# A change to a kernel

A Trainium2 kernel in raw Bass. Each change is traced through the code before it is run; then its result is given, and at the end why.

## The inputs

From the reference program:

~~~python
kernel_name = 'mk_gnn_resnorm_d2_gnn_r32_b10e23'
~~~

The reference program's inputs, by name, type and shape:

~~~text
x: float32 [3125, 256]
src: int32 [50000]
dst: int32 [50000]
edge_attr_64: float32 [50000, 64]
edge_weight: float32 [50000]
L0_gnn_kernel: float32 [256, 256]
L0_gnn_bias: float32 [256]
L1_gnn_eW1: float32 [576, 512]
L1_gnn_eb1: float32 [512]
L1_gnn_eW2: float32 [512, 256]
L1_gnn_eb2: float32 [256]
L1_gnn_nW1: float32 [512, 512]
L1_gnn_nb1: float32 [512]
L1_gnn_nW2: float32 [512, 256]
L1_gnn_nb2: float32 [256]
L1_gnn_ln_gamma: float32 [256]
L1_gnn_ln_beta: float32 [256]
~~~

## The kernel

This version passes the check below. Parts that the changes do not touch are left out, as marked.

~~~python
from contextlib import ExitStack
import concourse.bass as bass
from concourse import mybir
F32 = mybir.dt.float32
BF16 = mybir.dt.bfloat16
I32 = mybir.dt.int32
ALU = mybir.AluOpType
ACT = mybir.ActivationFunctionType
AX = mybir.AxisListType
P = 128
W = 64
SW = 32
TPI = 8
HT = TPI // 2
GPI = TPI // 2
TABLES = 3
GT = 2
D = 256
HID = 512
EA = 64
BPI = 5
NPI = BPI * P
EPS = 1e-5
FAR = 1 << 20
def build(nc, a, out, n_nodes, n_tiles):
    NG = n_tiles // 2
    NB = -(-n_nodes // NPI) * BPI
    NP = NB * P
    NK = NP // W
    NW = -(-n_nodes // SW)
    NWN = -(-n_nodes // W)
    QT = n_tiles // 4
    QA = 64
    TA = 4 * QA
    NGAT = 22
# ... lines 36 to 42 stand in the diff
    sum_of = [t // 2 for t in range(TA)] + [TA // 2 + t - TA for t in range(TA, n_tiles)]
    sum_tiles = [[t for t in range(n_tiles) if sum_of[t] == k] for k in range(sum_of[-1] + 1)]
    NS = len(sum_tiles)
    NBW = len(win_tiles)
    octet_tiles = [[t for k in range(4 * o, 4 * o + 4) for t in sum_tiles[k]] for o in range(NS // 4)]
    sum_pos = [0] * n_tiles
    octet_end, sums_at, evac_at, turn_at, add_at = [], {}, {}, {}, {}
    n_sums = 0
    for o, tiles in enumerate(octet_tiles):
        rounds = len(sum_tiles[4 * o])
        for r in range(rounds):
            for k in range(4 * o, 4 * o + 4):
                sum_pos[sum_tiles[k][r]] = n_sums
                n_sums += 1
            sums_at.setdefault(sum_tiles[4 * o + 3][r] + 1, []).append((o, r))
        octet_end.append(n_sums)
        last = tiles[-1]
        evac_at.setdefault(last + 2, []).append(o)
# ... lines 61 to 67 stand in the diff
    DSTART = 8
    ZF = 5
    ZV = 13
    FILL = 2
    CONST_STEPS = 11
    DM = 768
    dense_tiles = [[t, t + 1] for t in range(0, DP, 2)] + [[t] for t in range(DP, ND)]
    dense_of = [g for g, ts in enumerate(dense_tiles) for _ in ts]
    widths = [(0, 64, 10), (64, 96, 12), (96, DP, 16), (DP, 160, 12), (160, ND, 13)]
    dense_w = [next(w for lo, hi, w in widths if lo <= ts[0] < hi) for ts in dense_tiles]
    KC = NB * 16
    TR = NP + P
    NI = NB // BPI
    xk_d = nc.dram_tensor("xk_scratch", (NP, D), F32, kind="Internal").ap()
    table = [nc.dram_tensor(f"table{r}_scratch", (TR, D), F32, kind="Internal").ap() for r in range(TABLES)]
    A_d = nc.dram_tensor("A_scratch", (NP, HID), F32, kind="Internal").ap()
    B_d = nc.dram_tensor("B_scratch", (NP, HID), F32, kind="Internal").ap()
    deg_d = nc.dram_tensor("deg_scratch", (1, NP), F32, kind="Internal").ap()
    xk_f = xk_d.rearrange("n c -> (n c)")
    B_f = B_d.rearrange("n c -> (n c)")
    ctx = ExitStack()
    with ctx:
        def sb(c, name, shape, dt=F32):
            return c.enter_context(nc.sbuf_tensor(name, shape, dt))
        def pb(c, name, shape, dt=F32):
            return c.enter_context(nc.psum_tensor(name, shape, dt))
        def sem(name):
            return ctx.enter_context(nc.semaphore(name))
        def sems(name, n):
            return [sem(f"{name}{i}") for i in range(n)]
        def over_tiles(eng, body):
            body(0, True, False)
            with eng.Fori(1, n_tiles // TPI - 1) as i:
                body(eng.snap(i * TPI), False, False)
            body(n_tiles - TPI, False, True)
        def ahead(work, t, g, start, end):
# ... lines 104 to 122 left out
        iota = sb(ctx, "iota", [P, W])
        pid = sb(ctx, "pid", [P, 1])
        ident = sb(ctx, "ident", [P, P])
        dst_c = sb(ctx, "dst_c", [P, n_tiles])
        sci = sb(ctx, "sci", [P, n_tiles], I32)
        many_i = sb(ctx, "many_i", [P, 1], I32)
# ... lines 129 to 135 stand in the diff
        f_w = sem("f_w")
        f_gb = sem("f_gb")
        n_w = sem("n_w")
        wab = sb(ctx, "wab", [P, 4, HID])
        wa, wb = wab[:, 0:2, :], wab[:, 2:4, :]
        aggd = sb(ctx, "aggd", [P, NB, D])
        M = sb(ctx, "M", [P, NB, DM])
        flat = M.rearrange("p h c -> p (h c)")
        PARTS = 2 * TABLES * BPI * D
        sumT = flat[:, 0:4 * NP].rearrange("p (q n) -> p q n", q=4)
        h = flat[:, 4 * NP:4 * NP + NB * D].rearrange("p (b c) -> p b c", c=D)
        first_layer = ExitStack()
        bias = sb(first_layer, "bias", [P, D])
        base_i = sb(first_layer, "base_i", [P, NG], I32)
# ... lines 150 to 179 left out
        s_xst = sems("s_xst", BPI)
        def message_tables(dve, s_tab, first_pass):
            seq = [0]
            def step(ins):
                seq[0] += 1
# ... lines 185 to 195 stand in the diff
            dve.scalar_tensor_tensor(pack[:, 0:TA // 4], mbase[:, 2:TA:4], 4096.0, mbase[:, 0:TA:4], ALU.mult, ALU.add)
            step(dve.scalar_tensor_tensor(pack[:, TA // 4:NS // 2], mbase[:, TA + 1:n_tiles:2], 4096.0, mbase[:, TA:n_tiles:2],
                                          ALU.mult, ALU.add))
            step(dve.tensor_copy(pack_i[:, :], pack[:, :]))
            return seq[0]
# ... lines 201 to 222 left out
        def window_tables(dve, s_tab, more):
# ... lines 224 to 228 left out
            step(dve.tensor_scalar(base[:, :], base[:, :], float(W), None, ALU.add))
# ... lines 230 to 253 left out
        def neighbour_fast():
            st = ExitStack()
            with st:
# ... lines 257 to 288 left out
                win = sb(st, "win_q", [P, 2, D])
# ... lines 290 to 296 left out
                pick = sb(st, "pick_q", [P, 2, P])
# ... lines 298 to 303 left out
                ps_p = pb(st, "ps_p_q", [P, 512])
# ... lines 305 to 307 left out
                with nc.Block() as block:
                    xt = M[:, ZV:NB, :].rearrange("p h d -> p (h d)")[:, 0:NI * 2 * NPI].rearrange("p (i c n) -> p i c n", c=2, n=NPI)
                    @block.sync
                    def _(sp):
# ... lines 312 to 315 left out
                        sp.dma_start(chk[:, :, :], a["dst_row"].rearrange("o (p g e) -> (o p) g e", g=4, e=P)).then_inc(s_chk, 16)
# ... lines 317 to 323 left out
                        def rows(k):
# ... lines 325 to 327 left out
                            sp.dma_start(srow[:, k % 2, :, :], a["src_row"][:, t * P:(t + 4) * P].rearrange("o (j e) -> o j e", e=P)
                                         .broadcast_to([P, 4, P])).then_inc(q_srow[k % 2], 16)
# ... lines 330 to 334 left out
                        for k in range(NQD):
# ... lines 336 to 338 left out
                            for j in range(4):
                                g = sum_tiles[sum_of[t + j]][0]
                                at = sp.snap(sp.value_load(mbase_i[0:1, g:g + 1], min_val=0, max_val=NP - W) * D)
                                if k >= 2:
                                    sp.wait_ge(q_msg, k - 1)
                                sp.dma_start(win[j * SW:(j + 1) * SW, k % 2, :],
                                             xk_f[bass.ds(at, SW * D)].rearrange("(n c) -> n c", c=D)).then_inc(q_win[k % 2], 16)
                            if k == 1:
                                sp.dma_start(xkd[:, :, :], xk_d[0:DM, :].rearrange("(k p) c -> p k c", p=P)).then_inc(d_xk, 16)
                            if k == DEG_END + 5:
                                sp.wait_ge(s_deg, 2)
                                sp.dma_start(deg_d.rearrange("o (k r) -> (o k) r", r=W), degr[:, :]).then_inc(s_chk, 16)
                            if k == NQD - 1:
                                sp.wait_ge(s_chk, 32)
                            if k in (12, 15):
                                c = (k - 12) // 3
                                sp.dma_start(wa[:, c, :], a["eW1"][c * P:(c + 1) * P, :]).then_inc(n_w, 16)
                            if k in (18, 21):
                                c = (k - 18) // 3
                                sp.dma_start(wb[:, c, :], a["eW1"][D + c * P:D + (c + 1) * P, :]).then_inc(n_w, 16)
                    @block.vector
                    def _(dve):
# ... lines 361 to 403 left out
                        dve.tensor_reduce(bad[:, :], odd[:, :, :].rearrange("p a b -> p (a b)"), AX.X, ALU.add).then_inc(s_bad, 1)
# ... lines 405 to 436 left out
                        def digits(b):
# ... lines 438 to 442 left out
                            dve.tensor_tensor(hihot[:, b % 2, :, :], iotab[:, None, 0:NK].broadcast_to([P, DB, NK]),
                                              hi[:, cols][:, :, None].broadcast_to([P, DB, NK]), ALU.is_equal).then_inc(s_digit, 1)
                        def degrees(z):
                            dve.wait_ge(s_cnt, NDB + z)
                            if z == 0:
                                dve.tensor_copy(degc[:, :], ps_g[0:W, 0:NK]).then_inc(s_deg, 1)
                            else:
                                dve.tensor_copy(degr[:, :], ps_g[0:NK, W:2 * W]).then_inc(s_deg, 1)
# ... lines 451 to 453 left out
                        def onehots(k, j):
                            r, t = k % 2, ND + 4 * k
                            if j == 0:
# ... lines 457 to 465 left out
                                dve.tensor_tensor(hot[:, r, :, :], one[:, r, :, :],
                                                  w_c[:, t:t + 4][:, :, None].broadcast_to([P, 4, SW]), ALU.mult).then_inc(q_hot, 1)
                            dve.scalar_tensor_tensor(junk[:, j, :], srow[:, r, j, :], src_c[:, t + j:t + j + 1], tri[:, :], ALU.is_equal,
                                                     ALU.mult, accum_out=dup[:, r, j:j + 1]).then_inc(q_dup, 1)
                        def indices(k):
                            r, s, t = k % 2, 4 * (k % IQ), ND + 4 * k
                            dve.wait_ge(q_dup, 4 * k + 4)
                            dve.scalar_tensor_tensor(jump[:, r, :], dup[:, r, :], 1.0, spare_c[:, t:t + 4], ALU.min,
                                                     ALU.mult).then_inc(q_jump, 1)
# ... lines 475 to 478 left out
                            dve.tensor_tensor(idx[:, s:s + 4], jump[:, r, :], src_c[:, t:t + 4], ALU.add).then_inc(q_idx, 1)
                        def key_rows(t):
# ... lines 481 to 483 left out
                            dve.tensor_scalar(kr[:, t % 4, 0:n], iotaK[:, 0:n], key[:, t:t + 1], w_c[:, t:t + 1],
                                              ALU.is_equal, ALU.mult).then_inc(d_kr, 1)
                        def to_m(g):
                            n, first = dense_w[g], dense_tiles[g][0]
                            at = dve.value_load(mbase_i[0:1, first:first + 1], min_val=0, max_val=NP - W)
                            at = nc.s_assert_within(at, 0, DM - n, skip_runtime_bounds_check_because="checked with the windows in the setup")
# ... lines 490 to 492 left out
                            else:
                                dve.wait_ge(s_m, NB - ZV + 1)
# ... lines 495 to 497 left out
                            dve.tensor_tensor(cols, ps_k[:, g % 2, 0:NB * n].rearrange("p (h n) -> p h n", n=n), cols,
                                              ALU.add).then_inc(d_add, 1)
                        def block_sum(h):
# ... lines 501 to 505 left out
                            dve.tensor_tensor(aggd[:, h, :], ps_g[:, 0:D], bias[:, :], ALU.add).then_inc(d_aggc, 1)
# ... lines 507 to 526 left out
                    def _(act):
                        act.dma_start(bias[:, :], a["b0"].broadcast_to([P, D])).then_inc(s_bias, 16)
                        act.wait_ge(s_zero, 1)
                        zeros = M[:, 0:ZF, :].rearrange("p h c -> p (h c)")[:, 0:FW]
                        def fill(r):
                            act.dma_start(table[r].rearrange("(p a n) c -> p a (n c)", p=P, a=FILL),
                                          zeros[:, None, :].broadcast_to([P, FILL, FW])).then_inc(s_tables[r], 16)
# ... lines 534 to 544 left out
                        def square(t):
                            if t >= 4:
                                act.wait_ge(d_lw, t - 3)
                            act.activation(sq[:, t % 4, :], iotaK[:, 0:P], ACT.Square, bias=nlo[:, t:t + 1]).then_inc(d_sq, 1)
                        def low(t):
# ... lines 550 to 552 left out
                            act.activation(lw[:, t % 4, :], sq[:, t % 4, :], ACT.Relu, bias=1.0, scale=-1.0).then_inc(d_lw, 1)
                        def picked(k):
                            act.wait_ge(q_pick, k + 1)
                            if k >= 2:
                                act.wait_ge(q_msg, k - 1)
                            act.copy(pick[:, k % 2, :], ps_p[:, 0:P]).then_inc(q_pickc, 1)
# ... lines 559 to 589 left out
                    def _(pe):
# ... lines 591 to 601 left out
                        pe.matmul(ps_p[:, 0:1], ones[0:QT, :], bad[:, :], start=True, stop=True).then_inc(s_count, 1)
# ... lines 603 to 632 left out
                        def products(k):
# ... lines 634 to 637 left out
                            else:
                                pe.wait_ge(s_xcp, NB)
# ... lines 640 to 661 left out
                        for s in range(-4, 4 * NQD + 8):
# ... lines 663 to 673 left out
                            if j == 3 and k == DEG_END:
                                pe.wait_ge(s_deg, 1)
                                pe.transpose(ps_g[0:NK, W:2 * W], degc[:, :], ident[0:W, 0:W]).then_inc(s_cnt, 1)
# ... lines 677 to 679 left out
                    def _(pool):
# ... lines 681 to 686 left out
                        for i in range(4 * NQD):
# ... lines 688 to 695 left out
                            pool.indirect_dma_start(table[table_of[i]][:, :], bass.IndirectOffsetOnAxis(ap=idx[:, i % (4 * IQ):i % (4 * IQ) + 1], axis=0),
                                                    msg[:, s, :], None, compute_op=ALU.add).then_inc(q_add[s], 16)
# ... lines 698 to 703 left out
        def neighbour_pass():
            st = ExitStack()
            with st:
                srow = sb(st, "srow_n", [P, TPI, P], I32)
                win = sb(st, "win_n", [P, GPI, D])
# ... lines 709 to 715 left out
                pick = sb(st, "pick_n", [P, TPI, P])
                msg = sb(st, "msg_n", [P, TPI, D])
                ps_p = pb(st, "ps_p_n", [P, 2, HT * P])
                ps_m = pb(st, "ps_m_n", [P, TPI // 2, 2 * D])
                NTAB = 3
                with nc.Block() as block:
                    @block.sync
                    def _(sp):
                        sp.wait_ge(c_tab, NTAB)
                        def body(t, start, end):
                            for hh in range(2):
                                if not start:
                                    sp.wait_ge(c_dup, t + HT * hh + HT - TPI)
                                sp.dma_start(srow[:, HT * hh:HT * hh + HT, :],
                                             a["src_row"][:, bass.ds(t * P + HT * hh * P, HT * P)]
                                             .rearrange("o (j e) -> o j e", e=P).broadcast_to([P, HT, P])).then_inc(c_srow[hh], 16)
                                for g in (2 * hh, 2 * hh + 1):
                                    at = sp.snap(sp.value_load(base_i[0:1, bass.ds(t // 2 + g, 1)], min_val=0, max_val=NP - W) * D)
                                    if not start:
                                        sp.wait_ge(c_msg, t + 2 * g + 2 - TPI)
                                    sp.dma_start(win[0:W, g, :], xk_f[bass.ds(at, W * D)].rearrange("(n c) -> n c", c=D)).then_inc(c_win[g], 16)
                        over_tiles(sp, body)
                    @block.vector
                    def _(dve):
# ... lines 740 to 743 left out
                        dve.memset(whot[:, :, W:P], 0.0).then_inc(c_zero, 1)
                        window_tables(dve, c_tab, more)
                        def body(t, start, end):
                            for hh in range(2):
                                dve.wait_ge(c_srow[hh], t * 2 + 16)
                                for j in range(HT * hh, HT * hh + HT):
                                    at = bass.ds(t + j, 1)
# ... lines 751 to 755 left out
                                    dve.scalar_tensor_tensor(junk[:, j, :], srow[:, j, :], src_c[:, at], tri[:, :], ALU.is_equal,
                                                             ALU.mult, accum_out=dup[:, j:j + 1]).then_inc(c_dup, 1)
# ... lines 758 to 760 left out
                                dve.scalar_tensor_tensor(jump[:, js], dup[:, js], 1.0, spare_c[:, cols], ALU.min,
                                                         ALU.mult).then_inc(c_tab, 1)
# ... lines 763 to 766 left out
                                dve.tensor_tensor(idx[:, js], jump[:, js], src_c[:, cols], ALU.add).then_inc(c_idx, HT)
# ... lines 768 to 791 left out
                    def _(act):
                        def body(t, start, end):
                            for hh in range(2):
# ... lines 795 to 797 left out
                                act.copy(pick[:, HT * hh:HT * hh + HT, :],
                                         ps_p[:, hh, :].rearrange("p (j e) -> p j e", e=P)).then_inc(c_pickc, HT)
# ... lines 800 to 808 left out
                    def _(pool):
                        def body(t, start, end):
                            for j in range(TPI):
# ... lines 812 to 822 left out
                                pool.indirect_dma_start(table[j % GT][:, :], bass.IndirectOffsetOnAxis(ap=idx[:, j:j + 1], axis=0),
                                                        msg[:, j, :], None, compute_op=ALU.add).then_inc(c_add[j], 16)
                        pool.memset(win[W:P, :, :], 0.0).then_inc(c_zero, 1)
# ... lines 826 to 843 left out
        def over_windows(one_pass, which, first, windows):
            again = nc.values_load(many_i[0:1, 0:1], min_val=0, max_val=1)
            with nc.If(again > 0):
                with nc.Fori(first, windows) as _w:
# ... lines 848 to 860 left out
        n_ab = sem("n_ab")
        n_ev = sem("n_ev")
        NR = 6
        n_st = sems("n_st", NR)
        parts = []
        for n in (1, 2, 3, 4, 5, 5, 5):
# ... lines 867 to 879 stand in the diff
        nw1 = wts[:, 0:4, :]
        w2 = wts[:, 4:6, :].rearrange("p a (b n) -> p (a b) n", n=D)
        nw2 = wts[:, 6:8, :].rearrange("p a (b n) -> p (a b) n", n=D)
        eb2 = sb(ctx, "eb2", [P, 2])
        nb1 = sb(ctx, "nb1", [P, 4])
        gam = sb(ctx, "gam", [P, D])
        bet = sb(ctx, "bet", [P, D])
        nb2 = sb(ctx, "nb2", [P, D])
        gathers = ExitStack()
        gatA = sb(gathers, "gatA", [P, NGAT - 4, HID])
        def gat(t):
            i = t % NGAT
            return gatA[:, i, :] if i < NGAT - 4 else wab[:, i - NGAT + 4, :]
        m_tab = sem("m_tab")
        m_wc = sem("m_wc")
        m_ea = sems("m_ea", NQ)
        m_drow = sems("m_drow", ND_Q)
        m_win = sems("m_win", 8)
        m_gat = sems("m_gat", NGAT)
        m_sq = sem("m_sq")
        m_pick = sem("m_pick")
        m_hot = sem("m_hot")
        m_prod = sem("m_prod")
        m_join = sem("m_join")
        m_relu = sem("m_relu")
        m_sum = sem("m_sum")
        m_ev = sem("m_ev")
        m_tr = sem("m_tr")
        m_add = sem("m_add")
        MT = 3
        def message_sum(first_pass):
# ... lines 911 to 919 stand in the diff
                stats = sb(st, "stats_m" + tag, [P, 2, BPI, 6])
                mv = sb(st, "mv_m" + tag, [P, 2, BPI, 2])
                vare = sb(st, "vare_m" + tag, [P, 2, BPI])
                rstd = sb(st, "rstd_m" + tag, [P, 2, BPI])
                shift = sb(st, "shift_m" + tag, [P, 2, BPI])
                sst = sb(st, "sst_m" + tag, [P, HID])
                ps_p = pb(st, "ps_p_m" + tag, [P, PB, HID])
                ps_s = pb(st, "ps_s_m" + tag, [P, 2, HID])
                with nc.Block() as block:
                    @block.sync
                    def _(sp):
                        def chunk(c):
                            u, n = parts[c]
                            rows = slice(u * P, (u + n) * P)
                            if c >= 2:
                                sp.wait_ge(n_acc, c - 1)
                            for r in range(TABLES):
                                sp.dma_start(part[:, c % 2, r, 0:n, :], table[r][rows, :].rearrange("(s p) c -> p s c", p=P)
# ... lines 938 to 961 stand in the diff
                                c = part_of[b]
                                if z == "A" and b == parts[c][0] and 2 <= c < NPC - 3:
                                    chunk(c + 3)
                                if z == "B" and b == 2:
                                    edge_weights()
                                    for k in range(NQ):
                                        if k < ND_Q:
                                            dst_rows(k)
                                        features(k)
                                sp.wait_ge(n_ev, i + 1)
                                sp.dma_start((A_d if z == "A" else B_d)[b * P:(b + 1) * P, :], ring[:, i % NR, :]).then_inc(n_st[i % NR], 16)
                            for r in range(NR):
                                sp.wait_ge(n_st[r], stored["B"][r])
                        else:
                            edge_weights()
                            for k in range(NQ):
                                if k < ND_Q:
                                    dst_rows(k)
                                features(k)
                            sp.wait_ge(m_tab, MT)
                        for k in range(QT):
# ... lines 983 to 995 stand in the diff
                                c = (k - 40) // 10
                                sp.dma_start(nw1[:, c, :], a["nW1"][c * P:(c + 1) * P, :]).then_inc(f_w, 16)
                            if first_pass and k in (45, 55):
                                c = 2 * ((k - 45) // 10)
                                sp.dma_start(w2[:, c:c + 2, :], a["eW2"][c * P:(c + 2) * P, :].rearrange("(c p) n -> p c n", p=P)).then_inc(f_w, 16)
                            if first_pass and k in (65, 75):
                                c = 2 * ((k - 65) // 10)
                                sp.dma_start(nw2[:, c:c + 2, :], a["nW2"][c * P:(c + 2) * P, :].rearrange("(c p) n -> p c n", p=P)).then_inc(f_w, 16)
                            if first_pass and k == 80:
                                sp.dma_start(eb2[:, :], a["eb2_col"]).then_inc(f_w, 16)
                                sp.dma_start(nb1[:, :], a["nb1_col"]).then_inc(f_w, 16)
                                sp.dma_start(gam[:, :], a["gamma"].broadcast_to([P, D])).then_inc(f_gb, 16)
                                sp.dma_start(bet[:, :], a["beta"].broadcast_to([P, D])).then_inc(f_gb, 16)
                                sp.dma_start(nb2[:, :], a["nb2"].broadcast_to([P, D])).then_inc(f_gb, 16)
                    @block.gpsimd
                    def _(pool):
                        if first_pass:
                            for c, (u, n) in enumerate(parts):
# ... lines 1014 to 1017 left out
                            for r in range(NR):
                                pool.wait_ge(n_st[r], stored["A"][r])
                        for t in range(n_tiles):
                            if first_pass and t == NGAT - 4:
                                pool.wait_ge(n_ab, 2 * NB)
                            if t >= NGAT:
                                pool.wait_ge(m_sum, sum_pos[t - NGAT] + 1)
                            pool.indirect_dma_start(gat(t), None, A_d[:, :],
                                                    bass.IndirectOffsetOnAxis(ap=sci[:, t:t + 1], axis=0)).then_inc(m_gat[t % NGAT], 16)
                    @block.vector
                    def _(dve):
# ... lines 1029 to 1033 left out
                        def sums(c):
# ... lines 1035 to 1039 left out
                            step(dve.tensor_tensor(part[:, i, 0, 0:n, :], part[:, i, 0, 0:n, :], aggd[:, u:u + n, :], ALU.add))
                            dve.scalar_tensor_tensor(h[:, u:u + n, :], part[:, i, 0, 0:n, :], 0.0, h[:, u:u + n, :], ALU.max,
                                                     ALU.add).then_inc(n_acc, 1)
                        def spread(c):
# ... lines 1044 to 1054 left out
                            dve.tensor_scalar(vare[:, i, 0:n], mv[:, i, 0:n, 1], EPS, None, ALU.add).then_inc(n_var, 1)
                        def offset(c):
# ... lines 1057 to 1061 left out
                            dve.scalar_tensor_tensor(shift[:, i, 0:n], mv[:, i, 0:n, 0], -1.0, rstd[:, i, 0:n], ALU.mult,
                                                     ALU.mult).then_inc(n_nm, 1)
                        if first_pass:
# ... lines 1065 to 1068 left out
                                if c + 1 < NPC:
                                    sums(c + 1)
                                offset(c)
                                if c + 1 < NPC:
                                    spread(c + 1)
                            dve.wait_ge(n_acc, NPC)
# ... lines 1075 to 1082 stand in the diff
                                dve.wait_ge(m_sum, max(sum_pos[t - 4 * NQ:t + 4 - 4 * NQ]) + 1)
                            dve.tensor_tensor(hot[:, q:q + 4, :], iota[:, None, 0:SW].broadcast_to([P, 4, SW]),
                                              relS[:, t:t + 4][:, :, None].broadcast_to([P, 4, SW]), ALU.is_equal).then_inc(m_hot, 4)
# ... lines 1086 to 1092 stand in the diff
                            for z in range(2):
                                at[k + z] = dve.snap(nc.s_assert_within(
                                    (v >> 12) if z else (v & 4095), 0, NP - W,
                                    skip_runtime_bounds_check_because="mbase is kept within the nodes by message_tables"))
                        def add(k):
# ... lines 1098 to 1101 left out
                            cols = sumT[:, :, bass.ds(at.pop(k), SW)]
                            dve.tensor_tensor(cols, ps_s[:, o % 2, :].rearrange("p (q n) -> p q n", n=P)[:, :, j * SW:(j + 1) * SW],
                                              cols, ALU.add).then_inc(m_add, 1)
                        hots(0)
                        hots(4)
                        for s in range(n_tiles):
# ... lines 1108 to 1110 left out
                            for k in add_at.get(s, []):
                                if k % 2 == 0:
                                    columns(k)
                                add(k)
                        for s in sorted(add_at):
                            if s >= n_tiles:
                                for k in add_at[s]:
                                    if k % 2 == 0:
                                        columns(k)
                                    add(k)
                    @block.scalar
                    def _(act):
                        def norm(b):
# ... lines 1124 to 1126 left out
                            act.activation(h[:, b, :], h[:, b, :], ACT.Identity, bias=shift[:, i, z:z + 1],
                                           scale=rstd[:, i, z:z + 1]).then_inc(n_h, 1)
# ... lines 1129 to 1131 left out
                        def evacuated(i):
                            act.wait_ge(n_ab, i + 1)
                            if i >= NR:
                                act.wait_ge(n_st[i % NR], 16 * (i // NR))
                            act.copy(ring[:, i % NR, :], ps_p[:, i % PB, :]).then_inc(n_ev, 1)
                        if first_pass:
# ... lines 1138 to 1163 stand in the diff
                        def evac(o):
                            act.wait_ge(m_sum, octet_end[o])
# ... lines 1166 to 1182 stand in the diff
                    def _(pe):
                        def transposes(b):
                            pe.wait_ge(n_h, b + 1)
                            if b >= 2:
                                pe.wait_ge(n_tc, b - 1)
# ... lines 1188 to 1190 left out
                        def heads(i):
                            z, b = ab_ops[i]
                            if z == "A":
                                pe.wait_ge(n_tc, b + 1)
                            if i >= PB:
                                pe.wait_ge(n_ev, i - PB + 1)
                            for c in range(2):
                                mm = pe.matmul(ps_p[:, i % PB, :], aggd[:, b, c * P:(c + 1) * P], (wa if z == "A" else wb)[:, c, :],
                                               start=c == 0, stop=c == 1)
                            mm.then_inc(n_ab, 1)
                        if first_pass:
                            pe.wait_ge(n_w, 64)
                            transposes(0)
                            for i, (z, b) in enumerate(ab_ops):
                                if z == "A" and b + 1 < NB:
# ... lines 1206 to 1224 stand in the diff
                                pe.wait_ge(m_add, 4 * (o - 1))
                            pe.wait_ge(m_hot, ts[-1] // 4 * 4 + 4)
                            pe.wait_ge(m_relu, ts[-1] + 1)
                            for j, t in enumerate(ts):
                                pe.matmul(ps_s[j * SW:(j + 1) * SW, o % 2, :], hot[:, t % (4 * NQ), :], gat(t),
                                          start=r == 0, stop=r == len(sum_tiles[4 * o]) - 1).then_inc(m_sum, 1)
                        def turns(o):
                            pe.wait_ge(m_ev, o + 1)
# ... lines 1233 to 1245 stand in the diff
        over_windows(lambda: message_sum(False), [m_tab, m_wc, *m_ea, *m_drow, *m_win, *m_gat, m_sq, m_pick, m_hot, m_prod, m_join,
                                   m_relu, m_sum, m_ev, m_tr, m_add], 1, NW)
        gathers.close()
        f_h = s_xt[0:2]
        XST = 16
# ... lines 1251 to 1264 left out
        chunks = [(c, min(CH, NB - c)) for c in range(0, NB, CH)]
        NC = len(chunks)
        st = ExitStack()
        with st:
# ... lines 1269 to 1281 left out
            with nc.Block() as block:
                @block.sync
                def _(sp):
                    for c, (u, n) in enumerate(chunks):
# ... lines 1286 to 1288 left out
                        sp.dma_start(deg[:, i, 0:n * P], deg_d[:, u * P:(u + n) * P].broadcast_to([P, n * P])).then_inc(f_h[i], 16)
# ... lines 1290 to 1330 left out
                def _(act):
                    act.wait_ge(f_w, 160)
                    for c, (u, n) in enumerate(chunks):
                        for m in range(4):
# ... lines 1335 to 1337 left out
                            act.activation(uT[:, c % 2, m, 0:n * P], ps_z[:, m, 0:n * P], ACT.Relu, bias=nb1[:, m:m + 1]).then_inc(f_u, 1)
                @block.vector
                def _(dve):
                    dve.wait_ge(f_gb, 48)
                    def from_agg(c):
# ... lines 1343 to 1347 left out
                        for f in range(2):
                            dve.wait_ge(f_g, 2 * c + f + 1)
                            dve.scalar_tensor_tensor(aT[:, i, f, 0:n * P], deg[:, i, 0:n * P], eb2[:, f:f + 1],
                                                     ps_f[:, f, 0:n * P], ALU.mult, ALU.add).then_inc(f_a, 1)
                    def from_y(c):
                        u, n = chunks[c]
                        dve.wait_ge(f_hb, 2 * c + 2)
                        for s in range(n):
                            dve.wait_ge(f_o, u + s + 1)
                            dve.tensor_tensor(y[:, c % 2, s, :], ps_o[:, (u + s) % 2, 0:D], h[:, u + s, :], ALU.add).then_inc(f_y, 1)
                    def norm(c, z):
# ... lines 1359 to 1367 left out
                        dve.tensor_scalar(vare[:, 0:n], mv[:, 0:n, 1], EPS, None, ALU.add).then_inc(f_var, 1)
# ... lines 1369 to 1399 left out
                def _(pool):
                    pool.wait_ge(f_gb, 48)
                    def addends(c):
# ... lines 1403 to 1406 left out
                        pool.tensor_tensor(hbeta[:, i, 0:n, :], h[:, u:u + n, :], bet[:, None, :].broadcast_to([P, n, D]),
                                           ALU.add).then_inc(f_hb, 1)
                        pool.wait_ge(f_hb, 2 * c + 1)
                        pool.tensor_tensor(h[:, u:u + n, :], h[:, u:u + n, :], nb2[:, None, :].broadcast_to([P, n, D]),
                                           ALU.add).then_inc(f_hb, 1)
# ... lines 1412 to 1441 left out
def kernel(x, src, dst, edge_attr_64, edge_weight, L0_gnn_kernel, L0_gnn_bias, L1_gnn_eW1, L1_gnn_eb1, L1_gnn_eW2,
# ... lines 1443 to 1449 left out
    NP = -(-nodes // NPI) * NPI
# ... lines 1451 to 1483 left out
~~~

## The check

Each version is built for the chip and then run in the instruction-level simulator with its race detector on. The run must end, and the outputs must be finite and agree with the reference within bounds. A version can fail by a data race, a semaphore race, a deadlock, NaN or inf, wrong values, a read of memory that it has not written, or a refusal by the build. The simulator fills memory that was never written with NaN and refuses most reads of bytes that still belong to an earlier tile.

## Change 1, to the kernel above

~~~diff
--- before.py
+++ after.py
@@ -36,7 +36,6 @@
     ND_Q = 2
     IQ = 6
     NQ = 4
-    LEAD = 8
     PB = 6
     win_of = [t // 4 for t in range(TA)] + [QA + (t - TA) // 2 for t in range(TA, n_tiles)]
     win_tiles = [[t for t in range(n_tiles) if win_of[t] == b] for b in range(win_of[-1] + 1)]
@@ -61,7 +60,6 @@
         turn_at.setdefault(last + 3, []).append(o)
         for j in range(4):
             add_at.setdefault(last + 3 + j, []).append(4 * o + j)
-    start_at = {w[0]: [b] for b, w in enumerate(sum_tiles)}
     ND = 188
     DP = 128
     P1 = 36
@@ -129,7 +127,8 @@
         half = sb(ctx, "half", [P, BPI])
         mbase = sb(ctx, "mbase", [P, n_tiles])
         mbase_i = sb(ctx, "mbase_i", [P, n_tiles], I32)
-        nwin = sb(ctx, "nwin", [P, n_tiles])
+        nwin = sb(ctx, "nwin", [P, 2 * QT])
+        pidn = sb(ctx, "pidn", [P, 1])
         relS = sb(ctx, "relS", [P, n_tiles])
         pack = sb(ctx, "pack", [P, NS // 2])
         pack_i = sb(ctx, "pack_i", [P, NS // 2], I32)
@@ -185,11 +184,17 @@
                 ins.then_inc(s_tab, 1)
                 dve.wait_ge(s_tab, seq[0])
             if first_pass:
+                for g in (2, 3):
+                    dve.tensor_scalar(pidn[g * SW:(g + 1) * SW, :], pid[g * SW:(g + 1) * SW, :], -1.0, float(g * SW), ALU.mult, ALU.add)
                 step(dve.tensor_copy(mbase[:, :], first_b[:, :]))
             else:
                 step(dve.tensor_scalar(mbase[:, :], mbase[:, :], float(SW), None, ALU.add))
             dve.tensor_copy(mbase_i[:, :], mbase[:, :])
-            dve.tensor_scalar(nwin[:, :], mbase[:, :], pid[:, :], -1.0, ALU.add, ALU.mult)
+            for g in (2, 3):
+                rows = slice(g * SW, (g + 1) * SW)
+                dve.tensor_scalar(nwin[rows, :].rearrange("p (k j) -> p k j", j=2),
+                                  mbase[rows, :].rearrange("p (k j) -> p k j", j=4)[:, :, 2 * (g - 2):2 * (g - 2) + 2],
+                                  -1.0, pidn[rows, :], ALU.mult, ALU.add)
             dve.tensor_tensor(relS[:, 0:TA].rearrange("p (g j) -> p g j", j=2), dst_c[:, 0:TA].rearrange("p (g j) -> p g j", j=2),
                               mbase[:, 0:TA:2][:, :, None].broadcast_to([P, TA // 2, 2]), ALU.subtract)
             dve.tensor_tensor(relS[:, TA:n_tiles], dst_c[:, TA:n_tiles], mbase[:, TA:n_tiles], ALU.subtract)
@@ -867,13 +872,18 @@
             parts.append((sum(x for _, x in parts), n))
         NPC = len(parts)
         part_of = [c for c, (u, n) in enumerate(parts) for _ in range(n)]
-        ab_ops = []
-        for b in range(NB):
-            ab_ops.append(("A", b))
-            if b % 2 and b >= 3:
-                ab_ops.append(("B", (b - 3) // 2))
-        ab_ops += [("B", b) for b in range((NB - 3) // 2, NB)]
-        assert sorted(ab_ops) == sorted([(z, b) for z in "AB" for b in range(NB)])
+        bank_of, bank_after, free = [0] * n_tiles, [0] * n_tiles, [(j, -1) for j in range(PB)]
+        for t in range(0, n_tiles, 4):
+            for j, (bank, last) in zip((0, 3, 1, 2), free[:4]):
+                bank_of[t + j], bank_after[t + j] = bank, last + 1
+            free = free[4:] + [(bank_of[t + j], t + j) for j in range(4)]
+        def places(k):
+            if 4 * k < TA:
+                return [k]
+            return [TA // 4 + 2 * (k - TA // 4) + z for z in range(2)]
+        def quad_in(u):
+            return u if 4 * u < TA else TA // 4 + (u - TA // 4) // 2
+        ab_ops = [(z, b) for z in "AB" for b in range(NB)]
         stored = {z: [max([16 * (i // NR + 1) for i, op in enumerate(ab_ops) if op[0] == z and i % NR == r], default=0)
                       for r in range(NR)] for z in "AB"}
         wts = sb(ctx, "wts", [P, 8, HID])
@@ -911,9 +921,11 @@
             st = ExitStack()
             with st:
                 tag = "a" if first_pass else "b"
-                lhs = sb(st, "lhs_m" + tag, [P, 4 * NQ, P])
-                rhs = sb(st, "rhs_m" + tag, [P, 8, HID])
-                drow = sb(st, "drow_m" + tag, [SW, 4 * ND_Q, P], I32)
+                lhs = sb(st, "lhs_m" + tag, [P, 3 * NQ, P])
+                win = sb(st, "win_m" + tag, [P, 8, HID])
+                wea = sb(st, "wea_m" + tag, [P, HID])
+                ebias = sb(st, "ebias_m" + tag, [P, HID])
+                drow = sb(st, "drow_m" + tag, [P, 2 * ND_Q, P], I32)
                 hot = sb(st, "hot_m" + tag, [P, 4 * NQ, SW])
                 part = flat[:, 0:PARTS].rearrange("p (i r s c) -> p i r s c", i=2, r=TABLES, c=D)
                 ring = wts[:, 0:NR, :]
@@ -938,24 +950,27 @@
                                              ).then_inc(n_in[c % 2], 16)
                             sp.dma_start(h[:, u:u + n, :], a["x"][rows, :].rearrange("(s p) c -> p s c", p=P)).then_inc(n_in[c % 2], 16)
                         def edge_weights():
-                            for g in range(8):
-                                sp.dma_start(rhs[SW:SW + EA, g, :], a["eW1"][2 * D:2 * D + EA, :]).then_inc(m_wc, 16)
-                                sp.dma_start(rhs[SW + EA:SW + EA + 1, g, :], a["eb1"]).then_inc(m_wc, 16)
+                            for g in range(2):
+                                sp.dma_start(wea[g * EA:(g + 1) * EA, :], a["eW1"][2 * D:2 * D + EA, :]).then_inc(m_wc, 16)
                         def dst_rows(k):
                             t = 4 * k
-                            q = t % (4 * ND_Q)
+                            q = 2 * (k % ND_Q)
                             if k >= ND_Q:
                                 sp.wait_ge(m_sq, t + 4 - 4 * ND_Q)
-                            sp.dma_start(drow[:, q:q + 4, :], a["dst_row"][:, t * P:(t + 4) * P].rearrange("o (j e) -> o j e", e=P)
-                                         .broadcast_to([SW, 4, P])).then_inc(m_drow[k % ND_Q], 16)
+                            for g in range(2):
+                                sp.dma_start(drow[(2 + g) * SW:(3 + g) * SW, q:q + 2, :],
+                                             a["dst_row"][:, (t + 2 * g) * P:(t + 2 * g + 2) * P].rearrange("o (j e) -> o j e", e=P)
+                                             .broadcast_to([SW, 2, P])).then_inc(m_drow[k % ND_Q], 16)
                         def features(k):
                             t = 4 * k
-                            q = t % (4 * NQ)
+                            q = 3 * (k % NQ)
                             if k >= NQ:
                                 sp.wait_ge(m_prod, t + 4 - 4 * NQ)
-                            sp.dma_start(lhs[SW:SW + EA, q:q + 4, :], a["eaT"][:, t * P:(t + 4) * P].rearrange("f (j e) -> f j e", e=P)
+                            sp.dma_start(lhs[0:EA, q:q + 3, :], a["eaT"][:, t * P:(t + 3) * P].rearrange("f (j e) -> f j e", e=P)
                                          ).then_inc(m_ea[k % NQ], 16)
+                            sp.dma_start(lhs[EA:2 * EA, q, :], a["eaT"][:, (t + 3) * P:(t + 4) * P]).then_inc(m_ea[k % NQ], 16)
                         if first_pass:
+                            sp.dma_start(ebias[:, :], a["eb1"].broadcast_to([P, HID])).then_inc(m_wc, 16)
                             for c in range(5):
                                 chunk(c)
                             for i, (z, b) in enumerate(ab_ops):
@@ -983,13 +998,14 @@
                             t = 4 * k
                             if k >= ND_Q:
                                 dst_rows(k)
-                            for b in sorted(set(sum_of[t:t + 4])):
-                                at = sp.snap(sp.value_load(mbase_i[0:1, sum_tiles[b][0]:sum_tiles[b][0] + 1],
-                                                           min_val=0, max_val=NP - W) * HID)
-                                if b >= 8:
-                                    sp.wait_ge(m_prod, sum_tiles[b - 8][-1] + 1)
-                                sp.dma_start(rhs[0:SW, b % 8, :], B_f[bass.ds(at, SW * HID)].rearrange("(n c) -> n c", c=HID)
-                                             ).then_inc(m_win[b % 8], 16)
+                            for z, u in enumerate(places(k)):
+                                if u >= 8:
+                                    sp.wait_ge(m_prod, 4 * quad_in(u - 8) + 4)
+                                for g in range(2):
+                                    first = sum_tiles[sum_of[t + 2 * g + z]][0]
+                                    at = sp.snap(sp.value_load(mbase_i[0:1, first:first + 1], min_val=0, max_val=NP - W) * HID)
+                                    sp.dma_start(win[(2 + g) * SW:(3 + g) * SW, u % 8, :],
+                                                 B_f[bass.ds(at, SW * HID)].rearrange("(n c) -> n c", c=HID)).then_inc(m_win[u % 8], 16)
                             if k >= NQ:
                                 features(k)
                             if first_pass and k in (40, 50, 60, 70):
@@ -1075,8 +1091,15 @@
                             dve.memset(sumT[:, :, :], 0.0).then_inc(m_tab, 1)
                         else:
                             message_tables(dve, m_tab, False)
-                        dve.memset(lhs[SW + EA:SW + EA + 1, :, :], 1.0).then_inc(m_tab, 1)
-                        dve.wait_ge(m_tab, 2 if first_pass else MT + 1)
+                        if first_pass:
+                            for i in range(NB, 2 * NB):
+                                dve.wait_ge(n_ab, i + 1)
+                                if i == NB:
+                                    dve.wait_ge(n_ev, NB)
+                                    dve.wait_ge(m_wc, 16)
+                                dve.wait_ge(n_st[i % NR], 16 * (i // NR))
+                                dve.tensor_tensor(ring[:, i % NR, :], ps_p[:, i % PB, :], ebias[:, :], ALU.add).then_inc(n_ev, 1)
+                        dve.wait_ge(m_tab, 1 if first_pass else MT)
                         def hots(t):
                             q = t % (4 * NQ)
                             if t >= 4 * NQ:
@@ -1086,7 +1109,7 @@
                         def join(t):
                             dve.wait_ge(m_prod, t + 1)
                             dve.wait_ge(m_gat[t % NGAT], 16 * (t // NGAT) + 16)
-                            dve.tensor_tensor(gat(t), ps_p[:, t % PB, :], gat(t), ALU.add).then_inc(m_join, 1)
+                            dve.tensor_tensor(gat(t), ps_p[:, bank_of[t], :], gat(t), ALU.add).then_inc(m_join, 1)
                         at = {}
                         def columns(k):
                             v = dve.value_load(pack_i[0:1, k // 2:k // 2 + 1], min_val=0, max_val=(1 << 24) - 1)
@@ -1138,26 +1161,28 @@
                             norm(0)
                             transposed(0)
                             norm(1)
-                            for i, (z, b) in enumerate(ab_ops):
-                                if z == "A" and b + 1 < NB:
+                            for b in range(NB):
+                                if b + 1 < NB:
                                     transposed(b + 1)
-                                evacuated(i)
-                                if z == "A" and b + 2 < NB:
+                                if b + 2 < NB:
                                     norm(b + 2)
+                                evacuated(b)
                         else:
                             act.wait_ge(m_tab, MT)
-                        def square(b):
-                            t, n = sum_tiles[b][0], len(sum_tiles[b])
-                            q, d = t % (4 * NQ), t % (4 * ND_Q)
-                            act.wait_ge(m_drow[t // 4 % ND_Q], 16 * (t // 4 // ND_Q) + 16)
-                            if t >= 4 * NQ:
-                                act.wait_ge(m_prod, t + n - 4 * NQ)
-                            act.activation(lhs[0:SW, q:q + n, :], drow[:, d:d + n, :], ACT.Square, bias=nwin[0:SW, t:t + 1]).then_inc(m_sq, n)
-                        def pick(b):
-                            t, n = sum_tiles[b][0], len(sum_tiles[b])
-                            q = t % (4 * NQ)
-                            act.wait_ge(m_sq, t + n)
-                            act.activation(lhs[0:SW, q:q + n, :], lhs[0:SW, q:q + n, :], ACT.Relu, bias=1.0, scale=-1.0).then_inc(m_pick, n)
+                        def square(k):
+                            q, d = 3 * (k % NQ) + 1, 2 * (k % ND_Q)
+                            act.wait_ge(m_drow[k % ND_Q], 32 * (k // ND_Q) + 32)
+                            if k >= NQ:
+                                act.wait_ge(m_prod, 4 * (k - NQ) + 4)
+                            n = 2 // len(places(k))
+                            for z in range(0, 2, n):
+                                act.activation(lhs[2 * SW:P, q + z:q + z + n, :], drow[2 * SW:P, d + z:d + z + n, :], ACT.Square,
+                                               bias=nwin[2 * SW:P, 2 * k + z:2 * k + z + 1]).then_inc(m_sq, 2 * n)
+                        def pick(k):
+                            q = 3 * (k % NQ) + 1
+                            act.wait_ge(m_sq, 4 * k + 4)
+                            act.activation(lhs[2 * SW:P, q:q + 2, :], lhs[2 * SW:P, q:q + 2, :], ACT.Relu, bias=1.0,
+                                           scale=-1.0).then_inc(m_pick, 4)
                         def relu(t):
                             act.wait_ge(m_join, t + 1)
                             act.activation(gat(t), gat(t), ACT.Relu).then_inc(m_relu, 1)
@@ -1166,17 +1191,17 @@
                             if o >= 1:
                                 act.wait_ge(m_tr, o)
                             act.copy(sst[:, :], ps_s[:, o % 2, :]).then_inc(m_ev, 1)
-                        for b in range(NS):
-                            if sum_tiles[b][0] < LEAD:
-                                square(b)
-                                pick(b)
+                        for k in range(2):
+                            square(k)
+                            pick(k)
                         for s in range(n_tiles + 8):
                             if s < n_tiles:
-                                for b in start_at.get(s + LEAD, []):
-                                    square(b)
+                                ahead = s % 4 == 0 and s // 4 + 2 < QT
+                                if ahead:
+                                    square(s // 4 + 2)
                                 relu(s)
-                                for b in start_at.get(s + LEAD, []):
-                                    pick(b)
+                                if ahead:
+                                    pick(s // 4 + 2)
                             for o in evac_at.get(s, []):
                                 evac(o)
                     @block.tensor
@@ -1206,19 +1231,37 @@
                                     transposes(b + 1)
                                 heads(i)
                             pe.wait_ge(n_ev, 2 * NB)
-                        pe.wait_ge(m_wc, 256)
-                        pe.wait_ge(m_tab, 2 if first_pass else MT + 1)
-                        def prod(t):
-                            b = sum_of[t]
-                            if t % 4 == 0:
-                                pe.wait_ge(m_ea[t // 4 % NQ], 16 * (t // 4 // NQ) + 16)
-                            if t == sum_tiles[b][0]:
-                                pe.wait_ge(m_win[b % 8], 16 * (b // 8) + 16)
-                                pe.wait_ge(m_pick, sum_tiles[b][-1] + 1)
-                            if t >= PB:
-                                pe.wait_ge(m_join, t - PB + 1)
-                            pe.matmul(ps_p[:, t % PB, :], lhs[0:SW + EA + 1, t % (4 * NQ), :], rhs[0:SW + EA + 1, b % 8, :],
-                                      start=True, stop=True).then_inc(m_prod, 1)
+                        pe.wait_ge(m_wc, 48 if first_pass else 32)
+                        pe.wait_ge(m_tab, 1 if first_pass else MT)
+                        def quad(k):
+                            t, q = 4 * k, 3 * (k % NQ)
+                            def free(j):
+                                if bank_after[t + j]:
+                                    pe.wait_ge(m_join, bank_after[t + j])
+                            def feature(j, start):
+                                rows, col = (slice(EA, P), q) if j == 3 else (slice(0, EA), q + j)
+                                return pe.matmul(ps_p[:, bank_of[t + j], :], lhs[rows, col, :], wea[rows, :], start=start, stop=not start)
+                            def picked(j, start):
+                                rows = slice((2 + j // 2) * SW, (3 + j // 2) * SW)
+                                u = places(k)[j % 2 % len(places(k))]
+                                return pe.matmul(ps_p[:, bank_of[t + j], :], lhs[rows, q + 1 + j % 2, :], win[rows, u % 8, :],
+                                                 start=start, stop=not start)
+                            pe.wait_ge(m_ea[k % NQ], 32 * (k // NQ) + 32)
+                            free(0)
+                            free(3)
+                            feature(0, True)
+                            feature(3, True)
+                            free(1)
+                            free(2)
+                            pe.wait_ge(m_pick, t + 4)
+                            for u in places(k):
+                                pe.wait_ge(m_win[u % 8], 32 * (u // 8) + 32)
+                            feature(1, True)
+                            picked(0, False).then_inc(m_prod, 1)
+                            picked(2, True)
+                            picked(1, False).then_inc(m_prod, 1)
+                            feature(2, False).then_inc(m_prod, 1)
+                            picked(3, False).then_inc(m_prod, 1)
                         def sums(o, r):
                             ts = [sum_tiles[k][r] for k in range(4 * o, 4 * o + 4)]
                             if r == 0 and o >= 2:
@@ -1233,13 +1276,12 @@
                             for q in range(4):
                                 mm = pe.transpose(ps_s[:, o % 2, q * P:(q + 1) * P], sst[:, q * P:(q + 1) * P], ident[:, :])
                             mm.then_inc(m_tr, 1)
-                        for t in range(PB - 1):
-                            prod(t)
+                        quad(0)
                         for s in range(n_tiles + 8):
-                            if s + PB - 1 < n_tiles:
-                                prod(s + PB - 1)
                             for o, r in sums_at.get(s, []):
                                 sums(o, r)
+                            if s % 4 == 0 and s // 4 + 1 < QT:
+                                quad(s // 4 + 1)
                             for o in turn_at.get(s, []):
                                 turns(o)
         message_sum(True)
~~~

### Trace

1. The hunks in order.
- `LEAD` and `start_at` go.
- `nwin` shrinks to `[P, 2*QT]`; `pidn` `[P, 1]` is new.
- `message_tables` fills `pidn` and `nwin` on partitions 64..127 only.
- `bank_of`, `bank_after`, `places` and `quad_in` are new; `ab_ops` becomes all A, then all B.
- `lhs` has 12 columns, `rhs` becomes `win`, `wea` and `ebias` are new, `drow` is `[P, 4, P]`.
- SP: two DMAs each for weights, `drow`, features and each window place; `ebias` load on `m_wc`.
- DVE: the ones-row memset goes, B blocks are evacuated with a bias add, `join` reads `bank_of[t]`.
- ACT: evacuates A only, with `norm(b + 2)` moved earlier; `square`/`pick` go by quad.
- PE: `quad(k)` issues eight matmuls over row tiles, after `sums` in each trip.

2. Space. `lhs` drops 2 KiB, `drow` drops 2 KiB, `wea` and `ebias` add 2 KiB each, `win` equals `rhs`, and `nwin` is halved. The total falls slightly. PSUM stays at 6 + 2 banks.

3. Is the bias of the square right? `pidn = -pid + 32g`, and `nwin = -mbase + pidn`, so partition p of group g holds `-mbase - (p - 32g)`. Column 2k+z takes `mbase` of tile 4k + 2(g-2) + z. `drow` holds tiles t, t+1 on 64..95 and t+2, t+3 on 96..127. For 4k < TA one bias column 2k serves both tiles of a pair, which share a sum (`t // 2`). Beyond TA, n = 1 and each tile has its own column. Square then Relu(1 - x) gives the one-hot. Rows 0..63 of `nwin` are unwritten, but the read is `nwin[2 * SW:P, ...]`.

4. Is `pidn` written and visible before use? Two DVE writes precede `step(dve.tensor_copy(mbase...))`. DVE is strict FIFO and that step waits on the later instruction's completion, so both writes have ended. The earlier write of `pid` is in left-out lines. The old code read it in this same function, one step later. Nothing printed shows it late.

5. Operand layout. Features put tiles t..t+2 in `lhs[0:64, q:q+3]` and tile t+3 in `lhs[64:128, q]`. `square` writes `lhs[64:128, q+1:q+3]`, disjoint from that. `feature(3)` uses `slice(EA, P)` and column q; `picked(j)` uses rows 64..95 or 96..127 and column q+1+j%2. `win` rows for g = 0, 1 are those same quadrants. For k=64, `places` is [64, 65]; u=64 holds windows of tiles 256 and 258, u=65 those of 257 and 259, and `picked(1)` takes u=65 at row 64. Everything matches. Row starts 0, 64 and 96 are legal tile positions.

6. Semaphore totals. `m_drow`, `m_ea` and `m_win` receive two times 16 per use, and the waits ask for 32*(n)+32. The next use of each slot is gated: `dst_rows(2)` on `m_sq` 4, `features(4)` on `m_prod` 4, place 8 on `m_prod` 4. At u=72 (k=68), `quad_in(64)` = 64, so the wait is 260. `m_sq` rises by 4 per quad in both regimes. `m_prod` increments come after the last matmul of tiles 0, 1, 2, 3 in that order, as `join` expects.

7. `m_wc` has a new DVE wait at 16 while weights also increment it. Could the weights meet that wait? SP reaches `edge_weights()` at B, b==2, after `n_ev` >= NB+2. DVE produces that only after its `m_wc` wait. So only `ebias` can satisfy it. PE waits for 48 in the first pass and 32 later, and three and two DMAs give these.

8. `n_ev` has two producers. DVE waits `n_ev` >= NB before its first increment, so ACT's NB increments all come first. DVE writes `ring` only after `n_st[i % NR]` reaches 16*(i//NR), the completion of the store six back. PE's head i waits for `n_ev` i-5, freeing the bank. PE then waits 2*NB before any product uses `ps_p`. No ambiguity remains.

9. Does the earlier `norm(b + 2)` close a cycle? The part starts are 0, 1, 3, 6, 10, 15, 20. Parts 0..4 load up front; part 5 is issued by A block 3 and part 6 by A block 6. Norm(15) comes at b=13 and norm(20) at b=18, long after. Some lines of `norm` and of its prologue are left out, and the printed lines show no cycle.

10. `m_tab`: the memset increment is gone. First pass: `sumT` memset gives 1, waits ask 1. Later passes: three steps in `message_tables`, waits ask MT = 3.

11. Banks by hand. Quad 0: tiles 0,3,1,2 take banks 0,1,2,3. Quad 1: tiles 4,7 take 4,5; 5 takes 0 after join 1; 6 takes 2 after join 2. Quad 2: 8→3 after 3, 11→1 after 4, 9→4 after 5, 10→0 after 6. Quad 3: 12→2 after 7, 15→5 after 8, 13→3 after 9, 14→4 after 10. Each `bank_after` is the previous user's join count, so DVE never shares a bank with a new product.

12. Could those joins deadlock with PE's order? At s=8 PE runs sums, then quad(3), which needs join(9). A turn at s=8 placed after the quad would be fatal, since DVE's add at 8 precedes join(9). Turns stand at last+3: last is 7, 15, ... and later 4x+3, so s mod 4 is 2. Quads run only at s mod 4 = 0, so every turn needed by adds up to 4m was issued at 4m-2 or before. `sums` at 4m needs relu(4m-1), whose product is in quad m-1, already issued. ACT's `square(m+2)` needs quad m-2; `pick(m+1)` was done at 4m-4. `sums` at 8o+8 precedes the quad, so a DVE `hots` waiting for it is released too. The last quad, QT-1, is issued at s = n_tiles-8. No cycle is found.

13. Row tiles sharing a bank are a danger to check: different row tiles of one tiling mode may not write one bank and quadrant at once. The issue order is f0, f3 | f1, p0, p2 | p1, f2, p3. Each group uses disjoint rows and, by tile, disjoint banks: {0,3}, {1,0,2}, {1,2,3}. f1 shares rows with f0, so p0, issued after f1, starts after f0. p1 reuses p0's rows, and p0 ends no earlier than f1, since the Trainium skill's TensorE page says matmuls finish in program order. p3 shares rows with f3.

14. The tightest pair in issue order is p2 (rows 96..127) then f2 (rows 0..63) in one bank. f2 is issued after p1, which waits for p0's rows. No semaphore wait stands between them. p2 takes 32 rows and f2 64, so they are not row tiles of one tiling mode, the case for which the skill's PSUM page gives the collision; what is left is a residual risk.

15. Accumulation flags: the first matmul of each tile has start=True, the second start=False, and the four open groups occupy four banks, so no `first_mm` clears another's bits (the skill's PSUM page puts clearing at one bank).

16. Values: `eb1` now rides in B_d. An edge outside the window gets no bias, but its `hot` row is zero too, so nothing is lost. The ones row is no longer read. In `_`(act), the local `ahead` hides the outer helper, and no printed line there calls it.

17. Weighing. No certain fault was found. The riskiest new access is f2's write behind p2 in one bank from another row tile. A bank conflict would be the first failure if the checker demands more. The forecast is a pass.

Verdict before the run: it passes the check (chance of passing: 77 in 100).

### Result

The version passed the check. It also gave the right result on a Trainium2 chip.

## Why change 1 passed

A near version deadlocked:

~~~text
DeadlockException: Deadlock detected!
simulate(): machine quiescent with 9 timeline(s) still parked — deadlock:
  Core 0: DVE waits for PE, PE waits for DVE.
  The program has branches, so an instruction said to be still to come may never run.
  Core 0: DVE is stuck at I-18958 (EventSemaphore, just before kernel.py:1107): m_sum (Sem232) is 4 and must be >= 6. PE I-25865 (Matmult, kernel.py:1272) would add 1, but comes 8 instructions after I-25856, where PE is stuck; 779 more instructions would add to it.
[cut]
~~~

From that version to this one:

~~~diff
--- before.py
+++ after.py
@@ -1279,8 +1279,8 @@
                         quad(0)
                         for s in range(n_tiles + 8):
+                            for o, r in sums_at.get(s, []):
+                                sums(o, r)
                             if s % 4 == 0 and s // 4 + 1 < QT:
                                 quad(s // 4 + 1)
-                            for o, r in sums_at.get(s, []):
-                                sums(o, r)
                             for o in turn_at.get(s, []):
                                 turns(o)
~~~

The place most easily broken is PE's order in the trip s = 8. There `sums_at` holds (0, 1), since `sum_tiles[3][1] + 1` is 8, and `quad(3)` is due too. `quad(3)` waits for `m_join` 7, 8, 9 and 10 through `bank_after`.

DVE needs PE first. Its `hots(16)` waits for `max(sum_pos[0:4]) + 1`: tiles 0 to 3 have positions 0, 4, 1, 5, so the value is 6. Round 0 gives only 4 increments; the other four come from `sums(0, 1)`. This matches the message, `m_sum` "is 4 and must be >= 6".

In the near version `quad(3)` stood before that `sums`. PE likely parked at `free(2)`, the wait for join count 10, while DVE sat in `hots(16)` before `join(9)`. The message names the `m_sum` wait but not PE's; the call site of `hots` in the loop is left out.

The passing order issues `sums(o, r)` first. `sums(0, 1)` needs relu of tile 7, whose product is in `quad(1)`, so it can run. `m_sum` reaches 8, DVE goes on to the joins, and `quad(3)` gets its banks. The rule comes from the code and the message: PE's queue is in order, so work that releases DVE must precede a wait on DVE that can be met only after that release.

The trace in hindsight. The forecast was right. Step 12 decided it: it set `quad(3)`'s need of join(9) against the sums that release `hots`, the very cycle of the near run. It did not work out the value 6 that `hots(16)` asks. Step 11's banks and counts recount correctly.

Steps 4, 9 and 12 lean on left-out lines: the write of `pid`, parts of `norm`, and where DVE calls `hots`. The result settles steps 4 and 9 for this version in the simulator, and the chip gave the right result. Step 14's pair, p2 and f2 in one bank, raised no fault in the simulator.

To carry over. When a change issues matmuls in larger batches with waits on buffer release, check in each loop trip that the work which lets the releasing engine go on stands before the batch, using the first trip in which both fall due.
